# A change to a kernel

A Trainium2 kernel in raw Bass. Each change is traced through the code before it is run; then its result is given, and at the end why.

## The inputs

The reference program's inputs, by name, type and shape:

~~~text
x: float32 [1024, 512]
src: int32 [17408]
dst: int32 [17408]
L0_gnn_W: float32 [512, 512]
L0_gnn_b: float32 [512]
L0_gnn_diffusion_weights: float32 [4]
L0_ffn_Wg: float32 [512, 64]
L0_ffn_bg: float32 [64]
L0_ffn_W1: float32 [64, 512, 256]
L0_ffn_b1: float32 [64, 256]
L0_ffn_W2: float32 [64, 256, 512]
L0_ffn_b2: float32 [64, 512]
L0_ffn_gamma: float32 [512]
L0_ffn_beta: float32 [512]
L1_gnn_W1: float32 [512, 1024]
L1_gnn_att_src1: float32 [8, 128]
L1_gnn_att_dst1: float32 [8, 128]
L1_gnn_b1: float32 [1024]
L1_gnn_W2: float32 [1024, 512]
L1_gnn_att_src2: float32 [8, 64]
L1_gnn_att_dst2: float32 [8, 64]
L1_gnn_b2: float32 [512]
L1_ffn_Wr: float32 [512, 8]
L1_ffn_br: float32 [8]
L1_ffn_W1: float32 [8, 512, 256]
L1_ffn_b1: float32 [8, 256]
L1_ffn_W2: float32 [8, 256, 512]
L1_ffn_b2: float32 [8, 512]
~~~

## The kernel

This version passes the check below. Parts that the changes do not touch are left out, as marked.

~~~python
from contextlib import ExitStack
import concourse.bass as bass
from concourse import mybir
ALU = mybir.AluOpType
ACT = mybir.ActivationFunctionType
F32 = mybir.dt.float32
F32R = mybir.dt.float32r
BF16 = mybir.dt.bfloat16
F16 = mybir.dt.float16
I32 = mybir.dt.int32
U32 = mybir.dt.uint32
X = mybir.AxisListType.X
# ... lines 13 to 18 left out
def build(nc, ins, out):
# ... lines 20 to 29 left out
    HEADS, CH1 = ins["L1_gnn_att_src1"].shape
# ... lines 31 to 38 left out
    with ctx:
# ... lines 40 to 54 left out
        PS = ctx.enter_context(nc.psum_tensor("PS", [P, 8, 512], F32))
# ... lines 56 to 62 left out
        onesb = place("onesb", [P, P], BF16, 98 * KIB + 512)
        before = place("before", [P, P], BF16, 98 * KIB + 768)
        zerob = place("zerob", [P, 512], BF16, 99 * KIB)
# ... lines 66 to 175 left out
        both = place("both", [P, 2, N], F32, 176 * KIB)
# ... lines 177 to 292 left out
        with nc.Block() as block:
# ... lines 294 to 304 left out
            def _(pool):
# ... lines 306 to 315 left out
                pool.memset(onesb[:], 1.0)
                pool.memset(ones1[:], 1.0)
                pool.memset(zerob[:], 0.0)
# ... lines 319 to 549 left out
            def _(pe):
# ... lines 551 to 593 left out
                for t in range(NT):
# ... lines 595 to 597 left out
                        pe.wait_ge(s_mask, t - 1)
                    for h in range(2):
                        pe.matmul(PS[:, 2 * (t % 2) + h, :], onesb[:], zerob[:], start=True, stop=False)
                    with pe.Fori(first, last) as u:
                        slot = within(pe.snap(u % HOT), 0, HOT - 1)
                        pe.wait_ge(s_hot, u + 1)
                        for c in range(EC):
                            for h in range(2):
                                mm = pe.matmul(PS[:, 2 * (t % 2) + h, :], oh_dst[:, bass.ds(slot, 1), c, :],
                                               oh_src[:, bass.ds(slot, 1), c, h * 512:(h + 1) * 512],
                                               start=False, stop=False)
                        mm.then_inc(s_free, 1)
                    for h in range(2):
                        mm = pe.matmul(PS[:, 2 * (t % 2) + h, 0:2], onesb[:], zerob[:, 0:2], start=False, stop=True)
                    mm.then_inc(s_tile, 1)
                    if t:
                        turn_C(t - 1)
                    if t + 2 < NT:
                        turn_x(t + 2)
                    if t + 1 < NT:
                        first_h(t + 1)
                turn_C(NT - 1)
                def term(n, j, first, last):
                    i, t = n // NT + 1, n % NT
                    high, low = ((hi_x[:, j, :], by_tile(lo_x, j)) if i == 1 else
                                 (hi[i % 2][:, j, :], lo[i % 2][:, j, :]))
                    pe.matmul(PS[:, bank(n), :], adj[:, j, t * P:(t + 1) * P], high, start=first, stop=False)
                    return pe.matmul(PS[:, bank(n), :], adj[:, j, t * P:(t + 1) * P], low, start=False, stop=last)
                pe.wait_ge(s_ctm, NT)
                pe.wait_ge(s_mask, NT)
                for j in range(HELD):
                    pe.wait_ge(s_adj, j + 1)
                    for t in range(NT):
                        term(t, j, j == 0, False)
                for t in range(NT):
                    for j in range(HELD, NT):
                        if t == 0:
                            pe.wait_ge(s_adj, j + 1)
                        mm = term(t, j, False, j == NT - 1)
                    mm.then_inc(s_sum, 1)
                for n in range(NT, STEPS * NT):
                    pe.wait_ge(s_cur, n - 7 if n < NT + 2 else n - 1)
                    for j in range(NT):
                        if n % NT == 0:
                            pe.wait_ge(s_lo, n - NT + j + 1)
                        mm = term(n, j, j == 0, j == NT - 1)
                    mm.then_inc(s_sum, 1)
        def routing(name, X0, K, logits_w, bias_d, b2_d, xs, xln, xT, sb, prefetch, vectors):
            s_w, s_log, s_logm, s_exp, s_pick = (sem(f"{name}_{k}") for k in ("w", "logits", "moved", "exp", "pick"))
            s_rank, s_pos, s_sc, s_behind = (sem(f"{name}_{k}") for k in ("rank", "pos", "scattered", "behind"))
            s_chain, s_lead, s_gate = sem(name + "_chain"), sem(name + "_lead"), sem(name + "_gate")
            s_sw = sem(name + "_sw")
            s_tw, s_twm, s_ready = sem(name + "_tw"), sem(name + "_twm"), sem(name + "_ready")
            wg, bg, lg, top, idx = sb["wg"], sb["bg"], sb["lg"], sb["top"], sb["idx"]
            idxf, M, Mb, nm, sm, rm = sb["idxf"], sb["M"], sb["Mb"], sb["nm"], sb["sm"], sb["rm"]
            sw, swT, cnt, nb, cum, beg = sb["sw"], sb["swT"], sb["cnt"], sb["nb"], sb["cum"], sb["beg"]
            first, more, off, offo, nbi = sb["first"], sb["more"], sb["off"], sb["offo"], sb["nbi"]
            G, MG, pos, posi = sb["G"], sb["MG"], sb["pos"], sb["posi"]
            c0, c1, bycol, col, slots, late = (sb[k] for k in ("c0", "c1", "bycol", "col", "slots", "late"))
            owni, lowni, lstarti = sb["owni"], sb["lowni"], sb["lstarti"]
            b2s = sb["b2s"]
            LOGC = CAP.bit_length() - 1
            s_slots, s_slotp = sem(name + "_slots"), sem(name + "_slot_sums")
            V_FIRST, V_AHEAD, V_SLOTS = 5, 7, 12
            with nc.Block() as block:
                @block.sync
                def _(sp):
                    sp.dma_start(wg[:], logits_w.rearrange("(k p) n -> p k n", p=P)).then_inc(s_w, 16)
                    sp.dma_start(bg[:], bcast(bias_d, X0)).then_inc(s_w, 16)
                    sp.dma_start(b2s[:], b2_d).then_inc(s_w, 16)
                    sp.dma_start(xs[N * K:N * K + P, :], xln[:, 0, :]).then_inc(s_behind, 16)
                    prefetch(sp)
                    sp.wait_ge(s_behind, 16)
                @block.gpsimd
                def _(pool):
                    pool.wait_ge(s_pos, 1)
                    for t in range(NT):
                        for k in range(K):
                            pool.indirect_dma_start(xs, bass.IndirectOffsetOnAxis(posi[:, t, k:k + 1], 0),
                                                    xln[:, t, :], None).then_inc(s_sc, 16)
# ... lines 678 to 698 stand in the diff
                        for j in range(min(t, NT)):
                            pe.matmul(o, onesb[:], Mb[:, j, :], start=(j == 0), stop=(t == NT and j == NT - 1))
                        if t < NT:
                            mm = pe.matmul(o, before[:], Mb[:, t, :], start=(t == 0), stop=True)
                    pe.matmul(PS[:, 0, 0:X0], onesb[:], zerob[:, 0:X0], start=True, stop=True).then_inc(s_rank, 1)
                    vectors.products(pe, V_AHEAD, V_SLOTS)
                    pe.wait_ge(s_slots, 1)
                    pe.matmul(PS[:, 3, P:P + 3 * NO0], onec[0:X0, :].to_broadcast([X0, P]),
                              slots[:].rearrange("e a j -> e (a j)"), start=True, stop=True).then_inc(s_slotp, 1)
                    vectors.products(pe, V_SLOTS, len(vectors.chunks))
                    pe.wait_ge(s_sw, 1)
                    for t in range(NT):
                        mm = pe.transpose(PS[0:X0, t // 4, (t % 4) * P:(t % 4 + 1) * P], sw[:, t, :], ident[:])
                    mm.then_inc(s_tw, 1)
                @block.scalar
                def _(act):
                    for t in range(NT):
                        act.wait_ge(s_ready, t + 1)
                        act.activation(lg[:, t, :], lg[:, t, :], ACT.Exp, bias=nm[:, t:t + 1],
                                       accum_out=sm[:, t:t + 1]).then_inc(s_exp, 1)
                    vectors.move(act, V_FIRST, len(vectors.chunks))
                    act.wait_ge(s_tw, 1)
                    act.copy(swT[:], PS[0:X0, 0:2, :].rearrange("p a n -> p (a n)")).then_inc(s_twm, 1)
                @block.vector
                def _(dve):
                    n = [0]
                    def link(ins):
                        n[0] += 1
                        ins.then_inc(s_chain, 1)
                        dve.wait_ge(s_chain, n[0])
                    dve.wait_ge(s_w, 48)
                    for t in range(NT):
                        dve.wait_ge(s_log, t + 1)
                        dve.tensor_tensor(lg[:, t, :], PS[:, t % 2, 0:X0], bg[:], ALU.add).then_inc(s_logm, 1)
                        dve.wait_ge(s_logm, t + 1)
                        link(dve.tensor_reduce(nm[:, t:t + 1], lg[:, t, :], X, ALU.max))
                        dve.tensor_scalar(nm[:, t:t + 1], nm[:, t:t + 1], -1.0, None, ALU.mult).then_inc(s_ready, 1)
                    for t in range(NT):
                        dve.wait_ge(s_exp, t + 1)
                        dve.reciprocal(rm[:, t:t + 1], sm[:, t:t + 1])
                        link(dve.max(top[:, t, :], lg[:, t, :]))
                        link(dve.max_index(idx[:, t, :], top[:, t, :], lg[:, t, :]))
                    link(dve.tensor_copy(idxf[:], idx[:, :, 0:K]))
                    last = dve.tensor_tensor(M[:].rearrange("p t k e -> p (t k) e"),
                                             iotaf[:, 0:X0].unsqueeze(1).to_broadcast([P, NT * K, X0]),
                                             idxf[:].rearrange("p t k -> p (t k)").unsqueeze(2).to_broadcast(
                                                 [P, NT * K, X0]), ALU.is_equal)
                    link(last)
                    dve.tensor_tensor(Mb[:], M[:, :, 0, :], M[:, :, 1, :], ALU.add).then_inc(s_pick, 1)
                    link(dve.tensor_scalar(phalf[:], pcol[:], float(CAP), float(-CAP), ALU.is_ge, ALU.mult))
                    link(dve.tensor_tensor(phalf[:], phalf[:], pcol[:], ALU.add))
                    dve.wait_ge(s_rank, 1)
                    link(dve.tensor_copy(cnt[:], PS[:, 3, 0:X0]))
                    def summed(dst, src):
                        link(dve.tensor_tensor_scan(dst[:], src[:], src[:], 0.0, ALU.add, ALU.bypass))
                    def over_tokens(v):
                        return v[:].unsqueeze(1).to_broadcast([P, NT, X0])
                    rank = PS[:, 2, 0:NT * X0].rearrange("p (t e) -> p t e", e=X0)
                    link(dve.tensor_scalar(first[:], cnt[:], float(CAP), None, ALU.min))
                    link(dve.tensor_tensor(more[:], cnt[:], first[:], ALU.subtract))
                    summed(off, first)
                    summed(offo, more)
                    link(dve.tensor_tensor(offo[:], offo[:], more[:], ALU.subtract))
                    link(dve.tensor_scalar(offo[:], offo[:], off[:, X0 - 1:X0], None, ALU.add))
                    link(dve.tensor_tensor(off[:], off[:], first[:], ALU.subtract))
                    link(dve.scalar_tensor_tensor(beg[:], offo[:], float(-CAP), off[:], ALU.add, ALU.subtract))
                    link(dve.scalar_tensor_tensor(G[:], rank, float(CAP), over_tokens(beg), ALU.is_ge, ALU.mult))
                    link(dve.tensor_tensor(G[:], G[:], rank, ALU.add))
                    link(dve.tensor_tensor(G[:], G[:], over_tokens(off), ALU.add))
                    link(dve.tensor_tensor(MG[:], M[:], G[:].unsqueeze(2).to_broadcast([P, NT, K, X0]), ALU.mult))
                    link(dve.tensor_reduce(pos[:].rearrange("p t k -> p (t k)"), MG[:].rearrange(
                        "p t k e -> p (t k) e"), X, ALU.add))
                    dve.tensor_copy(posi[:], pos[:]).then_inc(s_pos, 1)
                    for t in range(NT):
                        last = dve.tensor_scalar(top[:, t, :], top[:, t, :], rm[:, t:t + 1], None, ALU.mult)
                    link(last)
                    for t in range(NT):
                        last = dve.tensor_scalar(sw[:, t, :], M[:, t, 0, :], top[:, t, 0:1], None, ALU.mult)
                    link(last)
                    for t in range(NT):
# ... lines 779 to 1284 left out
        class Tail:
# ... lines 1286 to 1519 left out
            def zeros(self, pe, n):
                for _ in range(n):
                    pe.matmul(PS[:, 0, :], onesb[:], zerob[:], start=True, stop=True)
            def pe_end(self, pe):
                self.zeros(pe, 7)
# ... lines 1525 to 1530 left out
                pe.matmul(PS[:, 6, 0:(NT + 1) * NX1], onesb[:], zerob[:, 0:(NT + 1) * NX1], start=True, stop=False)
                self.zeros(pe, 9)
                pe.wait_ge(self.s_pick, 1)
                pe.matmul(PS[:, 6, 0:NT * NX1], before[:], self.Mb[:].rearrange("p t e -> p (t e)"), start=False, stop=False)
                for j in range(NT):
                    mm = pe.matmul(PS[:, 6, (j + 1) * NX1:(NT + 1) * NX1].rearrange("p (t e) -> p t e", e=NX1), onesb[:],
                                   self.Mb[:, j:j + 1, :].to_broadcast([P, NT - j, NX1]), start=False, stop=(j == NT - 1))
                mm.then_inc(self.s_rank, 1)
                self.zeros(pe, 3)
# ... lines 1540 to 1566 left out
                self.zeros(pe, 22)
# ... lines 1568 to 1819 left out
        def attend(tag, KI, CH, xT, W, h, bias_d, adr, qdr, final):
# ... lines 1821 to 1886 left out
            s_bias, s_relu, s_sum, s_all, s_exp, s_O, s_ev, s_tr, s_xm, s_chain = (
# ... lines 1888 to 1890 left out
            s_a2, s_a2m, s_a2s = (sem(f"{tag}_next_{k}") for k in ("a", "a_moved", "a_sum"))
            W2_d = ins["L1_gnn_W2"].rearrange("(k p) n -> p k n", p=P)
            tail = Tail(zo, bias, s_max, s_h, s_exp, s_O, s_ev, s_oT, s_all) if final else None
            with nc.Block() as block:
# ... lines 1895 to 1926 left out
                def _(pool):
# ... lines 1928 to 1963 left out
                    for k in range(PAIRS):
# ... lines 1965 to 1974 left out
                        if not final and s == 5 and hd >= 2:
                            pool.wait_ge(s_a2m, hd - 1)
# ... lines 1977 to 1984 left out
                def _(act):
# ... lines 1986 to 2003 left out
                    def next_moved(hd):
                        act.wait_ge(s_a2, hd + 1)
                        wait(act, s_a2s, hd - 1)
                        act.copy(a2p[:, hd % 2, :], PS[:, 3, 0:NT * 2 * HEADS]).then_inc(s_a2m, 1)
                    def out(hd, half):
                        act.wait_ge(s_tr, 2 * hd + half + 1)
                        act.activation(x2T[:, hd, half * 512:(half + 1) * 512], PS[:, turned_bank(hd, half), :], ACT.Relu,
                                       bias=b1T2[:, hd:hd + 1]).then_inc(s_xm, 1)
# ... lines 2012 to 2051 left out
                        if final and k == 0:
                            h_moved(H0 - 1, unit_bank(H0 - 1))
                        if (hd, s) in H_MOVED:
                            h_moved(H_MOVED[hd, s], 3)
                        if not final and s == 6 and hd:
                            out(hd - 1, 0)
                        if not final and s == 1 and hd >= 2:
                            out(hd - 2, 1)
                        if not final and s == 3 and hd >= 2:
                            next_moved(hd - 2)
                    if not final:
                        out(HEADS - 2, 1)
                        out(HEADS - 1, 0)
                        out(HEADS - 1, 1)
                    else:
                        moved(HEADS - 1)
                        tail.act_end(act)
                @block.vector
                def _(dve):
                    def link(ins, n, s=s_chain):
                        ins.then_inc(s, 1)
                        dve.wait_ge(s, n)
                    def maxed(hd, t):
                        if t == 0:
                            dve.wait_ge(s_as, hd + 1)
                            wait(dve, s_q, hd - 1)
                        wait(dve, s_max, NT * hd + t)
                        dve.memset(spare[:, t:t + 1], 0.0)
                        dve.tensor_tensor_reduce(masked[:], wide(row_bank(hd)), mask[:, t, :], 1.0, -3.0e38, ALU.subtract, ALU.max,
                                                 mrow[:, hd % 2, t:t + 1]).then_inc(s_max, 1)
                    def counted(k):
                        dve.wait_ge(s_sum, k + 1)
                        dve.wait_ge(s_relu, k + 1)
                        dve.tensor_tensor(am[:, k % RING, :], RELU, am[:, k % RING, :], ALU.add).then_inc(s_all, 1)
                    def normed(hd):
                        if final:
                            dve.wait_ge(s_tr, hd + 1)
                        else:
                            dve.wait_ge(s_O, NT * hd + NT)
                        bank = 2 if final else 0
                        O = PS[:, bank:bank + NBK, 0:PER * (CH + 1)].rearrange("p b (t c) -> p b t c", c=CH + 1)
                        link(dve.tensor_scalar(dn[:, 0:NBK * PER].rearrange("p (b t) -> p b t", t=PER), O[:, :, :, CH],
                                               1e-16, None, ALU.add), 2 * hd + 1)
                        link(dve.reciprocal(rd[:, 0:NBK * PER], dn[:, 0:NBK * PER]), 2 * hd + 2)
                        scale = rd[:, 0:NBK * PER].rearrange("p (b t) -> p b t", t=PER).unsqueeze(3).to_broadcast(
                            [P, NBK, PER, CH])
                        if final:
                            dst = zo[:, :, hd * CH:(hd + 1) * CH]
                        else:
                            wait(dve, s_tr, 2 * hd)
                            dst = o1[:, 0:NBK * PER, :]
                        dst = dst.rearrange("p (b t) c -> p b t c", t=PER)
                        if final:
                            dve.tensor_tensor(dst, O[:, :, :, 0:CH], scale, ALU.mult).then_inc(s_ev, 1)
                        else:
                            for b in range(NBK):
                                dve.tensor_tensor(dst[:, b, :, :], O[:, b, :, 0:CH], scale[:, b, :, :], ALU.mult
                                                  ).then_inc(s_ev, 1)
                    dve.sem_inc(s_bm, 1)
                    dve.tensor_scalar(as02[:], ab[:, :, 0:HEADS], NEG_SLOPE, None, ALU.mult).then_inc(s_bm, 1)
                    for hd in range(2):
                        for t in range(NT):
                            maxed(hd, t)
                    for k in range(PAIRS):
                        hd, s = k // NT, k % NT
                        counted(k)
                        if hd and s == (3 if final else 1):
                            normed(hd - 1)
                        for ahead, t in maxima(hd, s):
                            maxed(ahead, t)
                        if final:
                            tail.dve_pair(dve, hd, s)
                    normed(HEADS - 1)
                    if not final:
                        dve.wait_ge(s_q, HEADS)
                        dve.wait_ge(s_a2s, HEADS - 2)
                        dve.wait_ge(s_a2, HEADS)
                        dve.tensor_tensor(ab[:].rearrange("p t h -> p (t h)"), PS[:, 4, 0:NT * 2 * HEADS], ab2[:],
                                          ALU.add)
                    if final:
# ... lines 2132 to 2140 stand in the diff
                        if hd >= 2:
                            pe.wait_ge(s_a3, 1)
                            for half in range(2):
                                mm = pe.matmul(PS[:, row_bank(hd) + half, :], sel[0:A3, hd:hd + 1].to_broadcast([A3, P]),
                                               a3[0:A3, half * 512:(half + 1) * 512], start=True, stop=True)
                            mm.then_inc(s_as, 1)
                            return
                        for half in range(2):
                            mm = pe.matmul(PS[:, row_bank(hd) + half, :], ident[0:2 * HEADS, hd:hd + 1].to_broadcast([2 * HEADS, P]),
                                           aTs[:, half * 512:(half + 1) * 512], start=True, stop=True)
                        mm.then_inc(s_as, 1)
                    def h_tile(i, bank):
                        for tile, half, columns_in, columns_out in UNITS[i]:
                            for k in range(KI):
                                mm = pe.matmul(PS[:, bank, columns_out], xT[:, k, tile * P:(tile + 1) * P],
                                               W[half][:, k, columns_in], start=(k == 0), stop=(k == KI - 1))
                        mm.then_inc(s_h, 1)
                    def h_ready(hd, s):
                        wait(pe, s_hm, h_units(hd, s))
                    def gather(hd, s):
                        h_ready(hd, s)
                        pe.wait_ge(s_exp, NT * hd + s + 1)
                        for d in range(NT):
                            if s == 0 and d % PER == 0:
                                wait(pe, s_ev, NBK * (hd - 1) + d // PER + 1)
                            mm = pe.matmul(PS[:, d // PER, (d % PER) * (CH + 1):(d % PER + 1) * (CH + 1)],
                                           PT[:, (NT * hd + s) % PR, d * P:(d + 1) * P], h[:, s, hd, :],
                                           start=(s == 0 and d % PER == 0),
                                           stop=(s == NT - 1 and d in (NT - 1, *range(PER - 1, NT, PER))))
                        mm.then_inc(s_O, 1)
                    def columns(hd, s):
                        h_ready(hd, s)
                        pe.wait_ge(s_exp, NT * hd + s + 1)
                        for half in range(2):
                            if s == 0:
                                wait(pe, s_oT, 2 * hd - 1 + half)
                            mm = pe.matmul(PS[0:CH + 1, half, :], h[:, s, hd, :],
                                           PT[:, (NT * hd + s) % PR, half * 512:(half + 1) * 512], start=(s == 0),
                                           stop=(s == NT - 1))
                            if half == 0 and s == NT - 1:
                                mm.then_inc(s_half, 1)
                        mm.then_inc(s_O, 1)
                    def rows(hd, moved):
                        pe.wait_ge(s_oT, 2 * hd + 2)
                        wait(pe, s_ev, hd)
                        wait(pe, s_hm, moved)
                        for d in range(NT):
                            mm = pe.transpose(PS[:, 2 + d // PER, (d % PER) * (CH + 1):(d % PER + 1) * (CH + 1)],
                                              oT[:, d * P:(d + 1) * P], ident[0:CH + 1, 0:CH + 1])
                        mm.then_inc(s_tr, 1)
                    def turned(hd, half, moved):
                        pe.wait_ge(s_ev, EVS * (hd + 1))
                        if hd < HEADS - 1:
                            wait(pe, s_xm, 2 * hd + half)
                            wait(pe, s_a2m, hd)
                        pe.wait_ge(s_hm, moved)
                        for d in range(NT // 2):
                            mm = pe.transpose(PS[:, turned_bank(hd, half), d * P:(d + 1) * P], o1[:, half * NT // 2 + d, :], ident[:])
                        mm.then_inc(s_tr, 1)
                    def next_scores(hd, bank, first=True, last=True):
                        pe.wait_ge(s_xm, 2 * hd + 2)
                        for t in range(NT):
                            mm = pe.matmul(PS[:, bank, t * 2 * HEADS:(t + 1) * 2 * HEADS], x2T[:, hd, t * P:(t + 1) * P],
                                           v2[:, hd, :], start=first and (last or t == 0),
                                           stop=last and (first or t == NT - 1))
                        mm.then_inc(s_a2, 1)
                    def q_row(hd):
                        pe.wait_ge(s_q, hd + 1)
                        pe.wait_ge(s_bm, 1)
                        for t in range(NT):
                            mm = pe.matmul(PS[:, 4 + t // 4, (t % 4) * P:(t % 4 + 1) * P],
                                           q4[:, hd % 2, t:t + 1].to_broadcast([P, P]), ident[:], start=True, stop=True)
                        mm.then_inc(s_q0, 1)
                    a_row(0)
                    if final:
                        pe.wait_ge(s_w2[0], 16)
                    for i in range(H0):
                        wait(pe, s_hm, i - 1)
                        h_tile(i, unit_bank(i))
                        if i == 0:
                            pe.wait_ge(s_bm, 1)
                            a_row(1)
                        if i == (H0 - 4 if final else 1):
                            q_row(0)
                    pe.wait_ge(s_hm, H0)
                    pe.wait_ge(s_ones, 1)
                    pe.wait_ge(s_max, 2 * NT)
                    turns = 0
                    for k in range(PAIRS):
                        hd, s = k // NT, k % NT
                        if k in A_ROW:
                            a_row(A_ROW[k])
                        columns(hd, s) if final else gather(hd, s)
                        if final and s == 1 and hd:
                            rows(hd - 1, h_before(hd, s))
                        if (hd, s) in H_AFTER:
                            wait(pe, s_hm, H_AFTER[hd, s])
                            if final:
                                if H_AFTER[hd, s] == NT:
                                    pe.wait_ge(s_w2[1], 16)
                                wait(pe, s_ev, hd if s else hd - 1)
                            else:
                                wait(pe, s_xm, turns)
                            h_tile(H_AFTER[hd, s], 3)
                        if final:
                            tail.pe_pair(pe, hd, s)
                        if not final and s == 1 and hd >= 2:
                            next_scores(hd - 2, 3)
                        if not final and s in (4, 7) and hd:
                            turned(hd - 1, s // 7, h_before(hd, s))
                            turns += 1
                    if final:
# ... lines 2253 to 2262 stand in the diff
        h2 = place("h2", [P, NT, HEADS, CH2 + 1], F32, 112 * KIB)
        phase()
        attend("a2", KF, CH2, x2T, W2t, h2, ins["L1_gnn_b2"], a_dram[1], q_dram[1], True)
_NAMES = ["x", "src", "dst", "L0_gnn_W", "L0_gnn_b", "L0_gnn_diffusion_weights", "L0_ffn_Wg", "L0_ffn_bg",
          "L0_ffn_W1", "L0_ffn_b1", "L0_ffn_W2", "L0_ffn_b2", "L0_ffn_gamma", "L0_ffn_beta", "L1_gnn_W1",
          "L1_gnn_att_src1", "L1_gnn_att_dst1", "L1_gnn_b1", "L1_gnn_W2", "L1_gnn_att_src2", "L1_gnn_att_dst2",
          "L1_gnn_b2", "L1_ffn_Wr", "L1_ffn_br", "L1_ffn_W1", "L1_ffn_b1", "L1_ffn_W2", "L1_ffn_b2"]
def kernel(**inputs):
    import numpy as np
    import concourse.bacc as bacc
    from concourse.bass_utils import run_bass_kernel_spmd
    nc = bacc.Bacc("TRN2", target_bir_lowering=False, num_devices=1)
    arrays, aps = {}, {}
    for name in _NAMES:
        a = np.ascontiguousarray(inputs[name])
        arrays["in_" + name] = a
        aps[name] = nc.dram_tensor("in_" + name, a.shape, mybir.dt.from_np(a.dtype), kind="ExternalInput").ap()
    out = nc.dram_tensor("out_0", inputs["x"].shape, F32, kind="ExternalOutput").ap()
    build(nc, aps, out)
    r = run_bass_kernel_spmd(nc, [arrays], core_ids=[0])
    return r.results[0]["out_0"]
~~~

## The check

Each version is built for the chip and then run in the instruction-level simulator with its race detector on. The run must end, and the outputs must be finite and agree with the reference within bounds. A version can fail by a data race, a semaphore race, a deadlock, NaN or inf, wrong values, a read of memory that it has not written, or a refusal by the build. The simulator fills memory that was never written with NaN and refuses most reads of bytes that still belong to an earlier tile.

## Change 1, to the kernel above

~~~diff
--- before.py
+++ after.py
@@ -678,21 +678,15 @@
                     pool.wait_ge(s_sc, 16 * NT * K)
                 @block.tensor
                 def _(pe):
-                    def zeros(n):
-                        for _ in range(n):
-                            pe.matmul(PS[:, 3, :], onesb[:], zerob[:], start=True, stop=True)
-                    zeros(14)
                     pe.wait_ge(s_w, 48)
                     for t in range(NT):
                         if t >= 2:
-                            zeros(1)
                             pe.wait_ge(s_logm, t - 1)
                         for k in range(KD):
                             mm = pe.matmul(PS[:, t % 2, 0:X0], xT[:, k, t * P:(t + 1) * P], wg[:, k, :],
                                            start=(k == 0), stop=(k == KD - 1))
                         mm.then_inc(s_log, 1)
                     vectors.products(pe, V_FIRST, V_AHEAD)
-                    zeros(16)
                     pe.wait_ge(s_pick, 1)
                     for t in range(NT + 1):
                         o = PS[:, 2 + t // 8, (t % 8) * X0:(t % 8 + 1) * X0]
@@ -2132,9 +2126,14 @@
                         tail.dve_end(dve)
                 @block.tensor
                 def _(pe):
+                    def zeros(n):
+                        for _ in range(n):
+                            pe.matmul(PS[:, 3, :], onesb[:], zerob[:], start=True, stop=True)
                     for t in range(NT):
                         mm = pe.transpose(PS[0:2 * HEADS, 4 + t // 4, (t % 4) * P:(t % 4 + 1) * P], ab[:, t, :], ident[:])
                     mm.then_inc(s_a, 1)
+                    if final:
+                        zeros(4)
                     pe.wait_ge(s_am, 1)
                     def a_row(hd):
                         wait(pe, s_max, NT * (hd if hd > 2 else hd - 1))
@@ -2253,10 +2252,16 @@
                         rows(HEADS - 1, len(UNITS))
                         tail.pe_end(pe)
                     else:
+                        pe.wait_ge(s_a2m, HEADS - 2)
+                        zeros(8)
                         turned(HEADS - 1, 0, len(UNITS))
+                        zeros(2)
                         turned(HEADS - 1, 1, len(UNITS))
                         next_scores(HEADS - 2, 4, True, False)
+                        zeros(2)
                         next_scores(HEADS - 1, 4, False, True)
+                        pe.wait_ge(s_xm, 2 * HEADS)
+                        zeros(16)
         W2t = [place(f"W2t{j}", [P, KF, HEADS * CH2 // 2], F32, 177 * KIB) for j in range(2)]
         phase()
         attend("a1", KD, CH1, xT, W1t, h1, ins["L1_gnn_b1"], a_dram[0], q_dram[0], False)
~~~

### Trace

1. The hunks in order.
   - Routing, PE: removes `zeros` and its calls of 14, 1 per `t >= 2`, and 16. They wrote PSUM bank 3 from `onesb` and `zerob`.
   - Attend, PE, top: defines `zeros(n)`, all 512 columns of bank 3 with `start=True`, and adds `zeros(4)` if `final`.
   - Attend, PE, non-final end: adds a wait on `s_a2m` at `HEADS - 2`, then `zeros(8)`, `zeros(2)`, `zeros(2)`, a wait on `s_xm` at `2 * HEADS`, and `zeros(16)`.

2. Routing: did any step need the removed writes? No semaphore was incremented there and no wait is removed. NT is 8: `t // 4` fills two banks of 512 and `t // 8` moves only t == NT to the next bank. At t = 8, `o` is `PS[:, 3, 0:X0]`, started by `start=(j == 0)` and closed at j = 7, so `cnt` reads bytes written by that chain. `PS[:, 3, P:P + 3 * NO0]` has its own `start=True`. The logits use banks 0 and 1, guarded by `s_logm` at t - 1, which stays. The body of `vectors.products` is left out, but the removal adds no access. The remaining use of `onesb` and `zerob` before `s_rank` is unchanged. Nothing here depends on the removed fill.

3. `zeros(4)` in the final call. Operands are legal: bf16 SBUF inputs, 512 fp32 columns, one bank. `pool.memset(onesb[:], 1.0)` and `pool.memset(zerob[:], 0.0)` belong to an earlier block. The neighbours are transposes into banks 4 and 5 before, and `pe.wait_ge(s_am, 1)` after. Does another engine hold bank 3 then? The printed ACT reads of bank 3 wait for `s_h`-driven moves, which PE issues later. DVE's `maxed` waits `s_as`. The mover behind `s_am` is not printed, but its data lie in banks 4 and 5. No conflict shows in the printed lines.

4. The non-final end. Who used bank 3 last? `next_scores(hd - 2, 3)` runs at s == 1, hd >= 2; ACT's `next_moved(hd - 2)` reads `PS[:, 3, 0:NT * 2 * HEADS]` and increments `s_a2m`. The last of these is for head HEADS - 3, so `s_a2m >= HEADS - 2` covers all of those reads. That closes the score copies.

5. What about `turned`? Its bank comes from `turned_bank(hd, half)`, whose definition is left out. The waits show its sharing: for `hd < HEADS - 1` it takes `wait(pe, s_xm, 2 * hd + half)`, the count of all earlier `out` reads, and `wait(pe, s_a2m, hd)`, the count of all earlier score copies out of bank 3. In the other direction, `h_tile(H_AFTER[hd, s], 3)` waits `wait(pe, s_xm, turns)`, meaning every turned half has been read before bank 3 is reused. These guards fit one shared bank, bank 3, for every head except the last.

6. Run the last trips of the loop. At hd = HEADS - 1, s = 4, PE calls `turned(HEADS - 2, 0)`; ACT reads it in `out(hd - 1, 0)` at s == 6. At s = 7, `turned(HEADS - 2, 1)` waits `s_xm >= 2 * (HEADS - 2) + 1`, transposes four tiles into bank 3 and raises `s_tr` to `2 * (HEADS - 2) + 2`. That is the last PE work in the loop.

7. PE's next instructions are `pe.wait_ge(s_a2m, HEADS - 2)` and `zeros(8)`. ACT raised `s_a2m` to HEADS - 2 at hd = HEADS - 1, s == 3, so the wait is already met. ACT reads the turned half in `out(HEADS - 2, 1)`, after its own loop, gated by `act.wait_ge(s_tr, 2 * hd + half + 1)`. Does anything hold `zeros(8)` behind that read? The read raises `s_xm` to `2 * (HEADS - 1)`, and PE waits for that value only in `next_scores(HEADS - 2, 4, True, False)`, behind `zeros(8)` and both further `turned` calls. The `s_ev` wait in `turned(HEADS - 1, 0)` also comes later. So PE overwrites bank 3 with zeros while ACT may be reading it, or before it does. The Trainium skill's PSUM page says a TensorE write and a ScalarE read on one bank and quadrant collide, with no arbitration by hardware.

8. The rest. The first `zeros(2)` and the second follow the same unordered read until `next_scores(HEADS - 2, ...)` waits `s_xm`; after it, bank 3 is free. `pe.wait_ge(s_xm, 2 * HEADS)` is reachable: two `out` per head. DVE's final read is bank 4, which `zeros(16)` leaves alone. No wait forms a cycle.

9. Weighing: routing and the final call look clean. The fault is `zeros(8)` on bank 3 against `out(HEADS - 2, 1)`, unordered on every schedule, provided `turned_bank` is 3 for head HEADS - 2 as the guards indicate. Zeroed activations would follow, but the race detector should meet the unordered pair first. The forecast is a data race.

Verdict before the run: it fails with a data race (chance of passing: 9 in 100).

### Result

The version failed with a data race.

~~~text
PsumBankConflict: PSUM bank conflict (core 0): Activation READ(PS) and the earlier PE WRITE(PS) both use PSUM bank 3, partitions 0-31, and nothing orders them: the earlier instruction is PE instruction #2640 and engine Activation is only synchronized with PE instructions through #2632.
Prior Instruction I-8725 :  PE Matmult out=[dt.float32@PS_set+1536:[[4096, 128], [1, 512]]] in=[dt.bfloat16@zerob_58_set:[[512, 128], [1, 512]], dt.bfloat16@onesb_56_set:[[128, 128], [1, 128]]] start_tensor_calc=True stop_tensor_calc=True tile_size=(128, 128) tile_position=(0, 0) 
Current Instruction I-7357 : ACT Activation wait:S[a1_tr]>=14 out=[dt.float32@x2T_6573_set+6656:[[8192, 128], [1, 512]]] in=[dt.float32@PS_set+1536:[[4096, 128], [1, 512]], dt.float32@b1T2_6575_set+6:[[8, 128], [1, 1]], 1, 0] func=ActivationFunctionType.Relu  update:S[a1_xm]++1
~~~

## Trying a fix

Step 7 found this. `S[a1_tr]>=14` is `out(HEADS - 2, 1)` with HEADS = 8; PE #2640 is a matmul of `zeros`, and ACT knows PE only through #2632. PE needs `s_xm` at 14 before `zeros(8)`: `s_a2m` counts score copies only, and `next_scores` waits too late.

~~~diff
--- before.py
+++ after.py
@@ -2254,4 +2254,5 @@
                     else:
                         pe.wait_ge(s_a2m, HEADS - 2)
+                        pe.wait_ge(s_xm, 2 * (HEADS - 1))
                         zeros(8)
                         turned(HEADS - 1, 0, len(UNITS))
~~~

The fourteenth increment of `s_xm` comes from the read in the message, so every later fill follows it. ACT needs only `s_tr` at 14 for that read, already issued, so no cycle forms. The fills between the last `turned` calls are safe if `turned_bank` avoids bank 3 for the last head; likely, since those calls had no `s_xm` wait in the passing version. That left-out line and another reader of bank 3 are the remaining risks. Chance of passing: 90 in 100.

The patched version passed the check.

The passing run confirms that the wait orders every filler behind the read, so the patch cures the fault; it was not run on a chip. It also places `turned(HEADS - 1, 0)` behind that read, which the passing version did not do. The forecast's "ACT needs only `s_tr` at 14" leaves out that ACT must first finish its own loop. The `s_a2m` wait was redundant even before the patch: `turned(HEADS - 2, 1)` already waits for the same count. Which banks `turned_bank` gives for the last head was a guess, since its definition is left out.

## Why change 1 failed

The deciding rule is on the Trainium skill's PSUM page: a TensorE write and a ScalarE read in one bank and quadrant must be ordered, because hardware does not arbitrate.

By that page a chip would be harmed (not run): a collision error with bad reads, or zeros in place of the transposed tile. Before the change no filler followed the tile, and reuse of the bank by `turned` and `next_scores` waited on `s_xm`.

The trace in hindsight. The forecast of the trace was right, and step 7 decided it. Step 8 is false where it says "The first `zeros(2)` and the second follow the same unordered read until `next_scores(HEADS - 2, ...)` waits `s_xm`": the second `zeros(2)` stands after that call, whose wait for 14 already covers `out(HEADS - 2, 1)`; only `zeros(8)` and the first `zeros(2)` precede it. Steps 5, 7 and 9 inferred bank 3 from guards because `turned_bank` is left out; the message's offset 1536 settles it for head 6, half 1. Step 3 rested partly on the left-out mover behind `s_am`; the patched version keeps bank 3 for `zeros(4)` and passes the check.

To carry over. When filler matmuls are added to a PSUM bank, list every pending reader of that bank on other engines and check that a wait ahead of the filler covers each one; a wait for one reader's semaphore does not cover a read that its engine issues later.
